# A change to a kernel

A Trainium2 kernel in raw Bass. Each change is traced through the code before it is run; then its result is given, and at the end why.

## The inputs

From the reference program:

~~~python
kernel_name = 'mk_flamingo_gated_d2_seqx_r4_6a0ac6'
~~~

The reference program's inputs, by name, type and shape:

~~~text
x: float32 [8, 512, 256]
ctx_1024: float32 [8, 512, 256]
mask_Bx1xS2_if1: int32 [8, 1, 512]
g_xattn: float32 [2]
g_ffn: float32 [2]
L0_xattn_wq: float32 [256, 256]
L0_xattn_bq: float32 [256]
L0_xattn_wk: float32 [256, 256]
L0_xattn_bk: float32 [256]
L0_xattn_wv: float32 [256, 256]
L0_xattn_bv: float32 [256]
L0_xattn_wo: float32 [256, 256]
L0_xattn_bo: float32 [256]
L0_ffn_wg: float32 [256, 8]
L0_ffn_fc1_w: float32 [8, 1024, 256]
L0_ffn_fc1_b: float32 [8, 1024]
L0_ffn_fc2_w: float32 [8, 1024, 256]
L0_ffn_fc2_b: float32 [8, 256]
L0_ffn_ln_gamma: float32 [256]
L0_ffn_ln_beta: float32 [256]
L1_xattn_q_map: float32 [256, 256]
L1_xattn_k_map: float32 [256, 256]
L1_xattn_v_map: float32 [256, 256]
L1_xattn_output_map: float32 [256, 256]
L1_ffn_weight: float32 [256, 256]
L1_ffn_bias: float32 [256]
~~~

## The kernel

This version passes the check below. Parts that the changes do not touch are left out, as marked.

~~~python
from contextlib import ExitStack
import concourse.bass as bass
from concourse import mybir
F32 = mybir.dt.float32
BF16 = mybir.dt.bfloat16
F32R = mybir.dt.float32r
I32 = mybir.dt.int32
ACT = mybir.ActivationFunctionType
ALU = mybir.AluOpType
AX = mybir.AxisListType
ds = bass.ds
P = 128
B, SEQ, D = 8, 512, 256
TPB = SEQ // P
NT = B * TPB
N = B * SEQ
KD = D // P
H, DH = 16, 16
G, HG = 4, 4
E, FF = 8, 1024
KF = FF // P
CAP = 2 * int(1.25 * ((N + E - 1) // E))
ZROWS = 2 * N // (P * B)
SLOTS = E * CAP // P
CHUNK = 5 * P
NCH = CAP // CHUNK
TILES = CHUNK // P
WIDE = CHUNK // 2
VW = DH + 1
TERM_ROWS = 3 * DH
HALF = P // 2
CENTRE = HALF - 4, HALF + 4
MAX_ROWS = HALF - 2, HALF + 2
FIRST_ROW = 0, HALF + 4
FP8_MAX = 448.0
HI, LO = range(2)
# ... lines 37 to 42 left out
        self.rows = self.ctx.enter_context(S.nc.sbuf_tensor(f"values{l}", [P, NT, H, VW], F32))
# ... lines 44 to 68 left out
        self.sem, self.k = sem, 0
    def up(self):
        self.k += 1
        return self.sem
def build(nc, a, out, stop=99):
    ctx = ExitStack()
    with ctx:
        S = Shared()
        S.nc, S.a, S.out, S.w = nc, a, out, {}
        S.sem = lambda name: ctx.enter_context(nc.semaphore(name))
        S.stage_sems, S.sems_ctx = [], ExitStack()
        def sb(name, shape, dt=F32):
            return ctx.enter_context(nc.sbuf_tensor(name, shape, dt))
# ... lines 82 to 84 left out
        S.X = sb("X", [P, NT, D])
        S.BIG = sb("BIG", [P, NT, D])
        S.ident = sb("ident", [P, P])
        S.identb = sb("identb", [P, P], BF16)
        S.onesb = sb("onesb", [P, P], BF16)
        S.triu = sb("triu", [P, P], BF16)
        S.rank8 = sb("rank8", [P, E])
        S.half = sb("half", [P, TPB])
        S.tg = sb("tg", [P, 4])
        S.w0 = sb("w0", [P, 4, KD, D])
# ... lines 95 to 103 left out
        S.b1T = sb("b1T", [P, E * KF])
        S.idx = sb("idx", [P, 2, NT])
        S.gate = sb("gate", [P, 2, NT])
        S.logit = sb("logit", [P, NT, E])
        S.slot_get = sb("slot_get", [P, SLOTS], I32)
        S.slot_put = sb("slot_put", [P, SLOTS], I32)
        S.amax = sb("amax", [P, B])
        S.wscale, S.wrscale = sb("wscale", [P, 1]), sb("wrscale", [P, 1])
        S.wquant = sb("wquant", [P, KD, D], BF16)
        S.qs = [dram(f"qs{l}", (H, 2, DH, N)) for l in range(2)]
        S.ks = [dram(f"ks{l}", (H, 2, DH, N)) for l in range(2)]
        S.key_centre = [dram(f"key_centre{l}", (8, N)) for l in range(2)]
        S.query_centre = dram("query_centre", (8, SEQ))
        S.outs = [dram(f"outs{l}", (B * G, HG, 32, SEQ)) for l in range(2)]
        S.normed = dram("normed", (N, D))
        S.ytok = dram("ytok", (E * CAP + 2 * N, D))
# ... lines 120 to 135 left out
    for sem in S.stage_sems:
        e.sem_clear(sem)
    S.stage_sems = []
def centre_rows(S):
    rows = S.BIG[0:B, 6 * TPB:8 * TPB, :].bitcast(F32R).rearrange("b (n t) d -> b n (t d)", n=4)
    return rows[:, 0:2, :], rows[:, 2, :], rows[:, 3, :]
def mask_buffer(S, b):
    first = 5 * TPB + (b % 2) * KD
# ... lines 144 to 153 left out
    def __init__(self, S, sb, sem, n="", sets=2):
        self.S, self.sets = S, sets
# ... lines 156 to 159 left out
        self.stated, self.agg, self.vard, self.powed, self.normed = (
            sem(f"{x}{n}") for x in ("stated", "agg", "vard", "powed", "normed"))
# ... lines 162 to 205 left out
EARLY_GROUPS = 3
UNITS = 2 * TPB
AHEAD = 2 * UNITS - 2
COLS = HG * TPB
ROUNDS_AHEAD = UNITS // 2 - 1
BLOCK = 32
# ... lines 212 to 216 left out
        self.S, self.l, self.ctx = S, l, ExitStack()
        sb = lambda name, shape, dt=F32: self.ctx.enter_context(S.nc.sbuf_tensor(f"i{l}_{name}", shape, dt))
# ... lines 219 to 221 left out
        spare = S.logit[:, :, :].rearrange("p t x -> p (t x)").rearrange("p (n c) -> p n c", c=COLS)
# ... lines 223 to 227 left out
        self.ld = [S.sem(f"i{l}_ld{j}") for j in range(EARLY_GROUPS)]
# ... lines 229 to 254 left out
        at = slice(HALF * hh, HALF * (hh + 1))
        mm = e.matmul(banks[hh], q[at, p, t * P:(t + 1) * P], k[at, p, :], start=True, stop=True)
# ... lines 257 to 264 left out
        last = e.tensor_reduce(nmax[:, :].rearrange("p (x y t) -> p x y t", x=2, y=2)[:, hh, p, t:t + 1], banks[hh],
                               AX.X, ALU.max, negate=True)
# ... lines 267 to 272 left out
    rows = q[MAX_ROWS[0]:MAX_ROWS[1], :, :].bitcast(F32).rearrange("s p (t i c) -> s (p t) i c", i=P // BLOCK, c=BLOCK)
# ... lines 274 to 278 left out
        self.made, self.taken, self.parted, self.turned, self.moved = (
            sem(f"ahead_{x}") for x in ("made", "taken", "parted", "turned", "moved"))
# ... lines 281 to 305 left out
    at = slice(b * SEQ, (b + 1) * SEQ)
# ... lines 307 to 316 left out
        out, src = moves[m]
        e.dma_start(out.bitcast(F32), src).then_inc(count, 16)
def dims_first(w, to):
    flat = w.rearrange("p k c -> p (k c)")
# ... lines 321 to 327 left out
    def __init__(self, sem, name, dst, full, parts, stored, steps=1):
        self.name, self.dst, self.full, self.parts, self.stored, self.steps = name, dst, full, parts, stored, steps
        self.depth = len(parts)
        self.done, self.taken, self.high, self.low = (sem(f"{x}_{name}") for x in ("done", "taken", "high", "low"))
# ... lines 332 to 354 left out
def project_values(e, out, w, src, which=range(TPB)):
    rows = as_tokens(out)
# ... lines 357 to 369 left out
    S.values = values = Values(S, 0)
    S.inputs = inputs = Inputs(S, 0)
    ctx, sb, ps, sem = scope(S, "p")
# ... lines 373 to 389 left out
        pC, pH = ps("pC", [P, KD, SEQ]), ps("pH", [P, KD, SEQ])
        pJ = [ps(f"pJ{j}", [P, KD, SEQ]) for j in range(2)]
        ahead = Ahead(inputs, (pC, pH), sem)
        one, counted = sem("one"), sem("counted")
        S.ld_c, S.ld_x = [sem(f"first_c{j}") for j in range(2)], [sem(f"ld_x{j}") for j in range(3)]
        S.ld_m, S.ld_small = [sem(f"ld_m{j}") for j in range(2)], sem("ld_small")
        ld_raw = {j: sem(f"ld_raw_{j}") for j in ("k0", "v0", "q0")}
        ld_mask, ld_g, ld_bias, ld_last = sem("ld_mask"), sem("ld_g"), sem("ld_bias"), sem("ld_last")
        id0, idd, tr, ev, vc, widened, biased = (sem(x) for x in ("id0", "idd", "tr", "ev", "vc", "widened", "biased"))
        ld_c = [sem(f"ld_c{j}", keep=True) for j in range(2)]
        ld, st = sem("ld"), sem("st")
# ... lines 401 to 418 left out
        def columns(bank):
            return bank.rearrange("p (k c) -> p k c", k=KD)
# ... lines 421 to 720 left out
EARLY_BATCHES = 6
SCALED_AHEAD = 3
EARLY, LATE = range(2)
class Division:
    ROWS = slice(0, EARLY_BATCHES * H), slice(EARLY_BATCHES * H, B * H)
    def __init__(self, S, l):
        self.S, self.ctx = S, ExitStack()
        sb = lambda name, shape, dt=F32: self.ctx.enter_context(S.nc.sbuf_tensor(f"d{l}_{name}", shape, dt))
# ... lines 729 to 732 left out
        self.inverted, self.high, self.low, self.picked, self.spread, self.scaled = (
            S.sem(f"d{l}_{x}") for x in ("inverted", "high", "low", "picked", "spread", "scaled"))
# ... lines 735 to 748 left out
        rows = self.ROWS[part]
# ... lines 750 to 752 left out
        rows = self.S.BIG[:, b * TPB + k * KD:b * TPB + (k + 1) * KD, :].rearrange("p t d -> p (t d)")
# ... lines 754 to 761 left out
        rows = self.ROWS[EARLY] if b < EARLY_BATCHES else slice(0, P)
# ... lines 763 to 767 left out
def attention(S, l):
    nc = S.nc
    S.division = division = Division(S, l)
    ctx, sb, ps, sem = scope(S, f"a{l}")
    U = UNITS
# ... lines 773 to 791 left out
        ld = [sem(f"ld{j}", keep=True) for j in range(G)]
# ... lines 793 to 1005 left out
def turn(e, S, out, src):
    for k in range(KD):
        for t in range(TPB):
            last = e.transpose(out[:, k, t * P:(t + 1) * P], src[:, t, k * P:(k + 1) * P], S.ident[:, :])
    return last
def apply_weight(e, out, srcT, w):
    for t in range(TPB):
        for k in range(KD):
            last = e.matmul(out[:, t, :], srcT[:, k, t * P:(t + 1) * P], w[:, k, :], start=(k == 0), stop=(k == KD - 1))
    return last
def over_tiles(v, n=TPB):
    return v[:, :].rearrange("p (o d) -> p o d", o=1).broadcast_to([P, n, D])
def output_product(e, S, out, b, w):
    for t in range(TPB):
        for k in range(KD):
            last = e.matmul(out[:, t, :], attended(S, b, k, t), w[:, k, :], start=(k == 0), stop=(k == KD - 1))
    return last
def route(S):
    nc, division = S.nc, S.division
    ctx, sb, ps, sem = scope(S, "r")
    with ctx:
        hT = [S.inputs.room[:, j, :].rearrange("p (k t) -> p k t", k=KD) for j in range(2)]
        nb = Norm(S, sb, sem)
        nb.use_shift(sb, sem)
        pH = ps("pH", [P, KD, SEQ])
        pY = [ps(f"pY{j}", [P, TPB, D]) for j in range(2)]
        pL = ps("pL", [P, NT, E])
# ... lines 1033 to 1039 stand in the diff
            return pH if late < 0 else pY[late % 2][:, :, :].rearrange("p t d -> p (t d)").rearrange("p (k q) -> p k q", k=KD)
        def take_turned(b, e, copy, taken):
            e.wait_ge(trh, b + 1)
            if b >= 2:
                e.wait_ge(ld, b - 1)
            copy(hT[b % 2], turned(b)[:, :, :]).then_inc(taken, 1)
        with nc.Block() as block:
            @block.tensor
            def _(e):
                def spread(b, k):
                    e.wait_ge(division.scaled, b * KD + k)
                    division.spread_rows(e, pD, b, k)
                def output(b):
                    e.wait_ge(division.scaled, (b + 1) * KD)
                    if b >= 2:
                        e.wait_ge(upd, b - 1)
                    output_product(e, S, pY[b % 2], b, S.w["wo0"]).then_inc(yd, 1)
                def turn_normed(b):
                    nb.wait(e, b)
                    if b <= LAST_OUTPUT + 1:
                        if b:
                            e.wait_ge(hte, b)
# ... lines 1062 to 1120 left out
            def _(e):
                for i in range(B):
                    x = S.X[:, tiles(i), :]
                    e.wait_ge(yd, i + 1)
                    e.scalar_tensor_tensor(out=x, in0=pY[i % 2][:, :, :], scalar=S.tg[:, 0:1], in1=x,
                                           op0=ALU.mult, op1=ALU.add).then_inc(upd, 1)
                    if i and i + SCALED_AHEAD - 1 < B:
                        division.scale(e, pD, i + SCALED_AHEAD - 1, 1)
                    e.wait_ge(upd, i + 1)
# ... lines 1130 to 1134 left out
                        division.invert(e, LATE)
                    if i == 1:
                        division.cut_low(e, LATE)
                    if i + SCALED_AHEAD < B:
                        division.scale(e, pD, i + SCALED_AHEAD, 0)
# ... lines 1140 to 1146 stand in the diff
def place(S):
    nc = S.nc
# ... lines 1149 to 1185 stand in the diff
                                        key_hot[qq % 2][:, m, :, :].rearrange("p s c -> p (s c)"),
                                        start=(qq == 0 and m == 0), stop=(qq == QUARTERS - 1 and m == QT - 1))
# ... lines 1188 to 1337 stand in the diff
        self.S, self.ctx = S, ExitStack()
        sb = lambda name, shape, dt=F32: self.ctx.enter_context(S.nc.sbuf_tensor(f"fc_{name}", shape, dt))
        parts = lambda name, shape: [sb(f"{name}_{p}", shape, F32R) for p in ("hi", "lo")]
        self.raw = sb("raw", [P, KF, D])
        self.w1T = [parts(f"w1T{x}", [P, KD, FF]) for x in range(2)]
        self.w2 = [sb(f"w2{x}", [P, KF, 2, D], F32R) for x in range(2)]
        self.turned = self.ctx.enter_context(S.nc.psum_tensor("fc_turned", [P, 4, P], F32))
        self.ldw1, self.ldw2, self.trw, self.wte, self.w2e = (
            S.sem(f"fc_{x}") for x in ("ldw1", "ldw2", "trw", "wte", "w2e"))
    def first_raw(self, raw):
        self.raw_of_first = raw
    def raw_fc1(self, n):
        return self.raw if n else self.raw_of_first
    def load_fc1(self, e, n):
        if n:
            e.wait_ge(self.w2e, n * 2 * self.GROUPS)
        e.dma_start(self.raw_fc1(n)[:, :, :], self.S.a["L0_ffn_fc1_w"][ds(n, 1), :, :].rearrange("o (j p) d -> p (o j) d", p=P)
                    ).then_inc(self.ldw1, 16)
    def load_fc2(self, e, n):
        if n:
            e.wait_ge(self.trw, (n + 1) * self.GROUPS)
        e.dma_start(self.raw[:, :, :], self.S.a["L0_ffn_fc2_w"][ds(n, 1), :, :].rearrange("o (j p) d -> p (o j) d", p=P)
                    ).then_inc(self.ldw2, 16)
    def turn_fc1(self, e, n, x, w):
        m, k, j0 = n * self.GROUPS + w, w // 2, (w % 2) * 4
        if w == 0:
            if past((n + 1) * 16):
                e.wait_ge(self.ldw1, (n + 1) * 16)
        if m:
            e.wait_ge(self.wte, m * 2)
        for j in range(4):
            last = e.transpose(self.turned[:, j, :], self.raw_fc1(n)[:, j0 + j, k * P:(k + 1) * P], self.S.ident[:, :])
        last.then_inc(self.trw, 1)
# ... lines 1371 to 1376 left out
    def take_fc1_high(self, e, n, x, w):
        m, k, j0 = n * self.GROUPS + w, w // 2, (w % 2) * 4
        e.wait_ge(self.trw, m + 1)
        if m:
            e.wait_ge(self.wte, 2 * m)
        e.activation(self.w1T[x][HI][:, k, j0 * P:(j0 + 4) * P], self.turned[:, :, :], ACT.Copy).then_inc(self.wte, 1)
    def take_fc1_low(self, e, n, x, w):
        m, k, j0 = n * self.GROUPS + w, w // 2, (w % 2) * 4
        e.wait_ge(self.wte, 2 * m + 1)
        e.tensor_tensor(self.w1T[x][LO][:, k, j0 * P:(j0 + 4) * P], self.turned[:, :, :],
                        self.w1T[x][HI][:, k, j0 * P:(j0 + 4) * P], ALU.subtract).then_inc(self.wte, 1)
    def cut_fc2_high(self, e, n, x, w):
        m, at = n * self.GROUPS + w, slice(2 * w, 2 * w + 2)
        if w == 0:
            e.wait_ge(self.ldw2, (n + 1) * 16)
        if m:
            e.wait_ge(self.w2e, 2 * m)
        e.activation(self.w2[x][:, at, HI, :], self.raw[:, at, :], ACT.Copy).then_inc(self.w2e, 1)
    def cut_fc2_low(self, e, n, x, w):
        m, at = n * self.GROUPS + w, slice(2 * w, 2 * w + 2)
        e.wait_ge(self.w2e, 2 * m + 1)
        e.tensor_tensor(self.w2[x][:, at, LO, :], self.raw[:, at, :], self.w2[x][:, at, HI, :], ALU.subtract).then_inc(self.w2e, 1)
    def cut_fc2(self, e, n, x, w):
        if w == 0:
            if past((n + 1) * 16):
                e.wait_ge(self.ldw2, (n + 1) * 16)
        at = slice(2 * w, 2 * w + 2)
        cut(e, self.w2[x][:, at, HI, :], self.w2[x][:, at, LO, :], self.raw[:, at, :], self.w2e,
            2 * (n * self.GROUPS + w))
def cut(e, hi, lo, src, count, before):
    e.tensor_copy(hi, src).then_inc(count, 1)
    if past(before + 1):
        e.wait_ge(count, before + 1)
    e.tensor_tensor(lo, src, hi, ALU.subtract).then_inc(count, 1)
def late_context(S):
    return S.w0[:, 0:2, :, :].rearrange("p a k d -> p (a k) d")
def experts(S):
    nc, a = S.nc, S.a
    ctx, sb, ps, sem = scope(S, "e")
    with ctx:
        parts = lambda name, shape: [sb(f"{name}_{p}", shape, F32R) for p in ("hi", "lo")]
        b2 = sb("b2", [P, D])
        rowsT = [parts(f"rowsT{j}", [P, KD, CHUNK]) for j in range(2)]
# ... lines 1420 to 1431 stand in the diff
        S.yst = yst = sem("yst", keep=True)
        fc, WG = S.fc, S.fc.GROUPS
        w1T, w2, turned = fc.w1T, fc.w2, fc.turned
        CHUNKS, STEPS = E * NCH, E * NCH * KF
        ROW_GROUPS = (0, 2), (2, 4), (4, 5)
# ... lines 1437 to 1439 left out
        with nc.Block() as block:
            @block.sync
            def _(e):
                e.dma_start(b2[:, :], a["L0_ffn_fc2_b"][0:1, :].broadcast_to([P, D])).then_inc(ldb, 16)
                for n in range(1, E):
                    fc.load_fc2(e, n)
                    if n + 1 < E:
                        fc.load_fc1(e, n + 1)
                    e.wait_ge(ye, n * NCH * TILES)
                    e.dma_start(b2[:, :], a["L0_ffn_fc2_b"][n:n + 1, :].broadcast_to([P, D])).then_inc(ldb, 16)
# ... lines 1450 to 1453 left out
            def _(e):
                def turn_rows(m, g):
# ... lines 1456 to 1460 left out
                    for k in range(KD):
                        for t in range(t0, t1):
                            last = e.transpose(turned[:, 2 * k + t - t0, :], rows[:, t, k * P:(k + 1) * P], S.ident[:, :])
                    last.then_inc(trr, 1)
                def hidden(s):
# ... lines 1466 to 1469 left out
                    for h in range(2):
# ... lines 1471 to 1474 left out
                        for k in range(KD):
                            for n_pass, (pl, pr) in enumerate(PASSES):
                                mm = e.matmul(pH[h][:, 0:WIDE], w1T[x][pl][:, k, f * P:(f + 1) * P],
# ... lines 1478 to 1522 left out
            def _(e):
                for s in range(STEPS):
# ... lines 1525 to 1532 left out
                    if s >= 3:
                        done = s - 3
# ... lines 1535 to 1541 left out
            def _(e):
# ... lines 1543 to 1548 left out
                def take_output(m):
                    def first(t):
# ... lines 1551 to 1556 left out
                    for t in range(TILES):
                        if t + 1 < TILES:
                            first(t + 1)
                        e.wait_ge(summed, m * TILES + t + 1)
                        e.tensor_tensor(y[:, t, :], pY[t][:, HI, :], y[:, t, :], ALU.add).then_inc(ye, 1)
                for g in range(len(ROW_GROUPS)):
                    take_rows(0, g)
                for s in range(STEPS + SKEW):
                    m, f = s // KF, s % KF
                    n = m // NCH
                    if s < STEPS:
                        if f in WEIGHT_STEPS and n + 1 < E:
                            w = WEIGHT_STEPS.index(f)
                            if m % NCH == 0:
                                fc.take_fc1(e, n + 1, (n + 1) % 2, w)
                            else:
                                fc.cut_fc2(e, n + 1, (n + 1) % 2, w)
                        if f in ROW_STEPS and m + 1 < CHUNKS:
                            take_rows(m + 1, ROW_STEPS.index(f))
                    if f == SKEW - 1 and m:
                        take_output(m - 1)
                    if s < STEPS:
                        e.wait_ge(hi, s + 1)
                        e.tensor_tensor(hid[s % 3][LO][:, :], full[s % 2][:, :], hid[s % 3][HI][:, :], ALU.subtract
# ... lines 1581 to 1602 stand in the diff
                        e.indirect_dma_start(S.ytok[:, :], bass.IndirectOffsetOnAxis(ap=S.slot_put[:, c:c + 1], axis=0),
                                             y[:, t, :], None).then_inc(yst, 16)
    fc.ctx.close()
def project_column(e, out, w, src, t):
    for k in range(KD):
        last = e.matmul(out[:, t, :], w[:, k, t * P:(t + 1) * P], src[:, k, :], start=(k == 0), stop=(k == KD - 1))
    return last
def project_whole(e, out, w, src):
    for t in range(KD):
        last = project_column(e, out, w, src, t)
    return last
def combine(S):
    nc = S.nc
    S.values = values = Values(S, 1)
    S.inputs = inputs = Inputs(S, 1)
    ctx, sb, ps, sem = scope(S, "c")
    with ctx:
        last = EARLY_GROUPS - 1
# ... lines 1621 to 1631 left out
        pC, pK = ps("pC", [P, KD, SEQ]), ps("pK", [P, KD, SEQ])
# ... lines 1633 to 1637 left out
        counted, turned_c, taken_c, v_done, v_taken, q_done, q_high, q_low = (sem(x) for x in (
            "counted", "turned_c", "taken_c", "v_done", "v_taken", "q_done", "q_high", "q_low"))
        got = [[sem(f"got{j}{kk}", keep=True) for kk in range(2)] for j in range(2)]
        added, centred, upd, trh, hte = (sem(x) for x in ("added", "centred", "upd", "trh", "hte"))
# ... lines 1642 to 1853 left out
    ctx, sb, ps, sem = scope(S, "m")
# ... lines 1855 to 1860 left out
        yd, upd, maxed, wtr, wte = (sem(x) for x in ("yd", "upd", "maxed", "wtr", "wte"))
# ... lines 1862 to 1932 left out
    ctx, sb, ps, sem = scope(S, "q")
    with ctx:
        am, scale, rscale, inv1, inv, floor = (sb(x, [P, 1]) for x in ("am", "scale", "rscale", "inv1", "inv", "floor"))
        top, kept, rec, factor, ones = sb("top", [1, 1]), sb("kept", [1, 1]), sb("rec", [1, 1]), sb("factor", [1, 1]), sb("ones", [1, P])
# ... lines 1937 to 2108 left out
~~~

## The check

Each version is built for the chip and then run in the instruction-level simulator with its race detector on. The run must end, and the outputs must be finite and agree with the reference within bounds. A version can fail by a data race, a semaphore race, a deadlock, NaN or inf, wrong values, a read of memory that it has not written, or a refusal by the build. The simulator fills memory that was never written with NaN and refuses most reads of bytes that still belong to an earlier tile.

## Change 1, to the kernel above

~~~diff
--- before.py
+++ after.py
@@ -1033,7 +1033,7 @@
         pD = ps("pD", [P, SEQ])
         zeros, zeroed, cleared = sb("zeros", [P, ZROWS, D]), sem("zeroed"), sem("cleared")
         kept = sem("kept")
-        yd, upd, trh, hte, hte_late, ld, lkept = (sem(x) for x in ("yd", "upd", "trh", "hte", "hte_late", "ld", "lkept"))
+        yd, upd, trh, hte, hte_late, ld = (sem(x) for x in ("yd", "upd", "trh", "hte", "hte_late", "ld"))
         LAST_OUTPUT, ON_VECTOR = B - SCALED_AHEAD - 1, B - 2
         def turned(b):
             late = b - LAST_OUTPUT - 2
@@ -1140,7 +1140,7 @@
                 for b in range(ON_VECTOR, B):
                     take_turned(b, e, e.tensor_copy, hte_late)
                 e.wait_ge(ld, B)
-                e.tensor_copy(S.logit[:, :, :], pL[:, :, :]).then_inc(lkept, 1)
+                e.tensor_copy(S.logit[:, :, :], pL[:, :, :])
     S.division.ctx.close()
     S.inputs.ctx.close()
     S.values.ctx.close()
@@ -1149,37 +1149,62 @@
     ctx, sb, ps, sem = scope(S, "l")
     QUARTERS, QT = 4, NT // 2
     sem = lambda name, keep=True: S.sem(f"l_{name}")
-    S.fc = ExpertWeights(S)
+    S.fc = fc = ExpertWeights(S)
+    S.gathered = [S.sem(f"e_gathered{j}") for j in range(2)]
     with ctx:
-        S.onehot = sb("onehot", [P, 2 * E, NT], BF16)
-        tot = sb("tot", [P, 2 * E, NT])
-        scan = [S.w[w][:, :, :].rearrange("p k (x t) -> p (k x) t", t=NT) for w in ("wq0", "wk0")]
+        onehot = sb("onehot", [P, 2 * E, NT], BF16)
+        chosen_of = [onehot[:, kk * E:(kk + 1) * E, :].rearrange("p x t -> p t x") for kk in range(2)]
         loc = sb("loc", [P, 2 * E, NT])
-        mine = sb("mine", [P, 2 * E, NT])
         sel, keep, at, t2, t3, c0, c1, place_of, key = (sb(x, [P, 2, NT]) for x in (
             "sel", "keep", "at", "t2", "t3", "c0", "c1", "place_of", "key"))
-        count, countb, partition = sb("count", [P, P]), sb("countb", [P, P], BF16), sb("partition", [P, 1])
+        count, countb, partition = sb("count", [P, P]), sb("countb", [P, P], BF16), sb("partition", [P, 2])
         unused, other = sb("unused", [P, SLOTS]), sb("other", [P, 3 * NT])
         held, lost, second, spare, token = (sb(x, [P, SLOTS]) for x in ("held", "lost", "second", "spare", "token"))
+        c0_wide = [S.w0[:, 2 * j:2 * j + 2, :, :].rearrange("p a k d -> p (a k d)").bitcast(BF16).rearrange("p (t q) -> p t q", q=P)
+                   for j in range(2)]
+        raw_first = sb("raw_first", [P, KF, D])
+        fc.first_raw(raw_first)
+        spare_rows = raw_first[:, :, :].rearrange("p j d -> p (j d)").bitcast(BF16).rearrange("p (t c) -> p t c", c=P)
+        key_wide = [spare_rows[:, n * SLOTS // P:(n + QT) * SLOTS // P, :].rearrange("p t c -> p (t c)").rearrange(
+            "p (t s) -> p t s", s=SLOTS) for n in (0, QT)]
+        tile_of = sb("tile_of", [P, NT, SLOTS], BF16)
         c0_hot = [sb(f"c0_hot{j}", [P, QT, P], BF16) for j in range(2)]
         key_hot = [sb(f"key_hot{j}", [P, QT, 2, SLOTS], BF16) for j in range(2)]
-        S.fc.first_raw(sb("raw_first", [P, KF, D]))
+        tile_ids = sb("tile_ids", [P, NT])
         lmax, lsum, rsum, gs, gc, gr = (sb(x, [P, NT]) for x in ("lmax", "lsum", "rsum", "gs", "gc", "gr"))
-        less, ex, score, is_top, rank = (sb(x, [P, NT, E]) for x in ("less", "ex", "score", "is_top", "rank"))
-        top, topr = sb("top", [P, 2, NT]), sb("topr", [P, 2, NT])
-        pC, pT = ps("pC", [P, 2 * E, NT]), ps("pT", [P, 2 * E, NT])
+        less, ex = (sb(x, [P, NT, E]) for x in ("less", "ex"))
+        rest = less
+        is_top, rank = (loc[:, kk * E:(kk + 1) * E, :].rearrange("p x t -> p (x t)").rearrange("p (t x) -> p t x", x=E) for kk in range(2))
+        top, topr, score = (sb(x, [P, 2, NT]) for x in ("top", "topr", "score"))
+        earlier, totals = sb("earlier", [P, NT], BF16), sb("totals", [P, 2 * E], BF16)
+        before = sb("before", [P, 2 * E, NT], BF16)
+        pC, pT = ps("pC", [P, 2 * E, NT]), ps("pT", [P, 2 * E])
         pS = ps("pS", [P, 2, SLOTS])
-        mm, ramps, vc, exd, chosen, scaled, marked, built, slotted = (sem(x) for x in (
-            "mm", "ramps", "vc", "exd", "chosen", "scaled", "marked", "built", "slotted"))
+        first_turned = [ps(f"turned{w}", [P, 4, P]) for w in range(fc.GROUPS - 1)] + [fc.turned]
+        counted, prefixed, ramps, vc, chosen, scalar_done, marked, built, slotted, tabled = (sem(x) for x in (
+            "counted", "prefixed", "ramps", "vc", "chosen", "scalar_done", "marked", "built", "slotted", "tabled"))
+        PLACED, KEYED, TABLED = 3, 1, 2
+        first_part = lambda w: (slice(None), w // 2, slice((w % 2) * 4 * P, ((w % 2) * 4 + 4) * P))
+        quarter = lambda qq: (qq // 2, slice(qq % 2 * QT, (qq % 2 + 1) * QT))
         with nc.Block() as block:
             @block.tensor
             def _(e):
-                e.wait_ge(chosen, 1)
-                flat = S.onehot[:, :, :].rearrange("p e t -> p (e t)")
-                e.matmul(pC[:, :, :].rearrange("p e t -> p (e t)"), S.triu[:, :], flat, start=True, stop=True).then_inc(mm, 1)
-                e.matmul(pT[:, :, :].rearrange("p e t -> p (e t)"), S.onesb[:, :], flat, start=True, stop=True).then_inc(mm, 1)
+                e.wait_ge(fc.ldw1, 16)
+                for w in range(fc.GROUPS):
+                    for j in range(4):
+                        last = e.transpose(first_turned[w][:, j, :], fc.raw_of_first[:, (w % 2) * 4 + j, w // 2 * P:(w // 2 + 1) * P],
+                                           S.ident[:, :])
+                    last.then_inc(fc.trw, 1)
+                for kk in range(2):
+                    e.wait_ge(chosen, kk + 1)
+                    for x in range(kk * E, (kk + 1) * E):
+                        last = e.matmul(pT[0:NT, x:x + 1], onehot[:, x, :], S.onesb[:, 0:1], start=True, stop=True)
+                    last.then_inc(counted, 1)
+                flat = lambda v: v.rearrange("p e t -> p (e t)")
+                e.matmul(flat(pC[:, :, :]), S.triu[:, :], flat(onehot[:, :, :]), start=True, stop=False)
+                e.wait_ge(prefixed, 3)
+                e.matmul(flat(pC[:, :, :]), S.onesb[0:NT, :], flat(before[0:NT, :, :]), start=False, stop=True).then_inc(counted, 1)
                 for qq in range(QUARTERS):
-                    S.fc.turn_fc1(e, 0, 0, qq)
                     e.wait_ge(built, qq + 1)
                     for m in range(QT):
                         last = e.matmul(pS[:, :, :].rearrange("p s c -> p (s c)"), c0_hot[qq % 2][:, m, :],
@@ -1188,150 +1213,190 @@
                     last.then_inc(slotted, 1)
             @block.sync
             def _(e):
-                S.fc.load_fc1(e, 0)
-                S.fc.load_fc2(e, 0)
-                S.fc.load_fc1(e, 1)
+                fc.load_fc1(e, 0)
+                fc.load_fc2(e, 0)
+                fc.load_fc1(e, 1)
             @block.scalar
             def _(e):
                 e.wait_ge(vc, 2)
-                e.activation(ex[:, :, :], less[:, :, :], ACT.Exp).then_inc(exd, 1)
-                for w in range(S.fc.GROUPS):
-                    S.fc.take_fc1_high(e, 0, 0, w)
-                    S.fc.cut_fc2_high(e, 0, 0, w)
+                e.activation(ex[:, :, :], less[:, :, :], ACT.Exp).then_inc(scalar_done, 1)
+                for w in range(fc.GROUPS):
+                    e.wait_ge(fc.trw, w + 1)
+                    e.activation(fc.w1T[0][HI][first_part(w)], first_turned[w][:, :, :], ACT.Copy).then_inc(fc.wte, 1)
+                e.wait_ge(fc.ldw2, 16)
+                for w in range(fc.GROUPS):
+                    e.activation(fc.w2[0][:, 2 * w:2 * w + 2, HI, :], fc.raw[:, 2 * w:2 * w + 2, :], ACT.Copy).then_inc(fc.w2e, 1)
+                e.wait_ge(tabled, KEYED)
+                for qq in range(QUARTERS):
+                    kk, t = quarter(qq)
+                    if qq >= 2:
+                        e.wait_ge(marked, 2 * (qq - 1))
+                    for src, wide, n in ((key, key_wide, SLOTS), (c0, c0_wide, P)):
+                        v = src[:, kk, t]
+                        e.activation(wide[qq % 2][:, :, :], v.rearrange("p (t o) -> p t o", o=1).broadcast_to(
+                            [P, QT, n]), ACT.Copy).then_inc(scalar_done, 1)
             @block.vector
             def _(e):
                 c = Chain(vc)
                 each_expert = lambda v: v.rearrange("p (t o) -> p t o", o=1).broadcast_to([P, NT, E])
+                each_tile = lambda v: v.rearrange("p (o x) -> p o x", o=1)
+                ranks = each_tile(S.rank8[:, :]).broadcast_to([P, NT, E])
+                def done():
+                    e.wait_ge(c.sem, c.k)
                 e.tensor_reduce(lmax[:, :], S.logit[:, :, :], AX.X, ALU.max).then_inc(c.up(), 1)
-                e.wait_ge(c.sem, c.k)
+                done()
                 e.tensor_tensor(less[:, :, :], S.logit[:, :, :], each_expert(lmax[:, :]), ALU.subtract).then_inc(c.up(), 1)
-                e.wait_ge(exd, 1)
+                done()
+                e.scalar_tensor_tensor(out=rank[:, :, :], in0=less[:, :, :], scalar=0.0, in1=ranks,
+                                       op0=ALU.is_equal, op1=ALU.mult).then_inc(c.up(), 1)
+                done()
+                e.tensor_reduce(topr[:, 0, :], rank[:, :, :], AX.X, ALU.max).then_inc(c.up(), 1)
+                done()
+                e.tensor_tensor(chosen_of[0], ranks, each_expert(topr[:, 0, :]), ALU.is_equal).then_inc(chosen, 1)
+                e.wait_ge(scalar_done, 1)
+                e.wait_ge(chosen, 1)
+                e.scalar_tensor_tensor(out=rest[:, :, :], in0=chosen_of[0], scalar=-2.0, in1=ex[:, :, :],
+                                       op0=ALU.mult, op1=ALU.add).then_inc(c.up(), 1)
+                done()
+                e.tensor_reduce(top[:, 1, :], rest[:, :, :], AX.X, ALU.max).then_inc(c.up(), 1)
+                done()
+                e.tensor_tensor(is_top[:, :, :], rest[:, :, :], each_expert(top[:, 1, :]), ALU.is_equal).then_inc(c.up(), 1)
+                done()
+                e.tensor_tensor(rank[:, :, :], is_top[:, :, :], ranks, ALU.mult).then_inc(c.up(), 1)
+                done()
+                e.tensor_reduce(topr[:, 1, :], rank[:, :, :], AX.X, ALU.max).then_inc(c.up(), 1)
+                done()
+                e.tensor_tensor(chosen_of[1], ranks, each_expert(topr[:, 1, :]), ALU.is_equal).then_inc(chosen, 1)
+                e.wait_ge(counted, 1)
+                e.tensor_copy(totals[0:NT, 0:E], pT[0:NT, 0:E]).then_inc(c.up(), 1)
+                over_tile = lambda v, n: v.rearrange("p (x o) -> p x o", o=1).broadcast_to([NT, n, NT])
+                masks = each_tile(earlier[0:NT, :]).broadcast_to([NT, E, NT])
+                e.wait_ge(ramps, 7)
+                done()
+                e.tensor_tensor(before[0:NT, 0:E, :], masks, over_tile(totals[0:NT, 0:E], E), ALU.mult).then_inc(prefixed, 1)
+                e.tensor_reduce(top[:, 0, :], ex[:, :, :], AX.X, ALU.max).then_inc(c.up(), 1)
+                e.wait_ge(counted, 2)
+                e.tensor_copy(totals[0:NT, E:2 * E], pT[0:NT, E:2 * E]).then_inc(c.up(), 1)
+                done()
+                e.tensor_tensor(before[0:NT, E:2 * E, :], masks, over_tile(totals[0:NT, E:2 * E], E), ALU.mult).then_inc(prefixed, 1)
+                e.wait_ge(prefixed, 2)
+                e.tensor_tensor(before[0:NT, E:2 * E, :], before[0:NT, E:2 * E, :], over_tile(totals[0:NT, 0:E], E), ALU.add
+                                ).then_inc(prefixed, 1)
+                e.tensor_scalar(S.idx[:, :, :], topr[:, :, :], -1.0, float(E), ALU.mult, ALU.add).then_inc(c.up(), 1)
                 e.tensor_reduce(lsum[:, :], ex[:, :, :], AX.X, ALU.add).then_inc(c.up(), 1)
-                e.wait_ge(c.sem, c.k)
-                e.reciprocal(rsum[:, :], lsum[:, :]).then_inc(c.up(), 1)
-                e.wait_ge(c.sem, c.k)
-                e.tensor_tensor(score[:, :, :], ex[:, :, :], each_expert(rsum[:, :]), ALU.mult).then_inc(c.up(), 1)
-                e.wait_ge(c.sem, c.k)
-                for kk in range(2):
-                    e.tensor_reduce(top[:, kk, :], score[:, :, :], AX.X, ALU.max).then_inc(c.up(), 1)
-                    e.wait_ge(c.sem, c.k)
-                    e.tensor_tensor(is_top[:, :, :], score[:, :, :], each_expert(top[:, kk, :]), ALU.is_equal).then_inc(c.up(), 1)
-                    e.wait_ge(c.sem, c.k)
-                    ranks = S.rank8[:, :].rearrange("p (o x) -> p o x", o=1).broadcast_to([P, NT, E])
-                    e.tensor_tensor(rank[:, :, :], is_top[:, :, :], ranks, ALU.mult).then_inc(c.up(), 1)
-                    e.wait_ge(c.sem, c.k)
-                    e.tensor_reduce(topr[:, kk, :], rank[:, :, :], AX.X, ALU.max).then_inc(c.up(), 1)
-                    e.wait_ge(c.sem, c.k)
-                    e.tensor_tensor(is_top[:, :, :], ranks, each_expert(topr[:, kk, :]), ALU.is_equal).then_inc(c.up(), 1)
-                    e.wait_ge(c.sem, c.k)
-                    ins = e.tensor_copy(S.onehot[:, kk * E:(kk + 1) * E, :].rearrange("p x t -> p t x"), is_top[:, :, :])
-                    if kk == 0:
-                        ins.then_inc(c.up(), 1)
-                        e.scalar_tensor_tensor(out=score[:, :, :], in0=is_top[:, :, :], scalar=-2.0, in1=score[:, :, :],
-                                                     op0=ALU.mult, op1=ALU.add).then_inc(c.up(), 1)
-                        e.wait_ge(c.sem, c.k)
-                    else:
-                        ins.then_inc(chosen, 1)
-                e.tensor_scalar(S.idx[:, :, :], topr[:, :, :], -1.0, float(E), ALU.mult, ALU.add).then_inc(c.up(), 1)
-                e.tensor_tensor(gs[:, :], top[:, 0, :], top[:, 1, :], ALU.add).then_inc(c.up(), 1)
-                e.wait_ge(c.sem, c.k)
-                e.tensor_scalar(gc[:, :], gs[:, :], 1.1920929e-07, None, ALU.max).then_inc(c.up(), 1)
-                e.wait_ge(c.sem, c.k)
-                e.reciprocal(gr[:, :], gc[:, :]).then_inc(c.up(), 1)
-                e.wait_ge(c.sem, c.k)
-                e.tensor_tensor(S.gate[:, :, :], top[:, :, :],
-                                      gr[:, :].rearrange("p (o t) -> p o t", o=1).broadcast_to([P, 2, NT]), ALU.mult).then_inc(c.up(), 1)
-                e.wait_ge(chosen, 1)
-                e.wait_ge(mm, 2)
-                e.tensor_copy(tot[:, :, :], pT[:, :, :]).then_inc(c.up(), 1)
-                e.wait_ge(c.sem, c.k)
-                src = tot
-                for n, d in enumerate((1, 2, 4, 8, 16)):
-                    dst = scan[n % 2]
-                    e.tensor_tensor(dst[:, :, d:NT], src[:, :, d:NT], src[:, :, 0:NT - d], ALU.add).then_inc(c.up(), 1)
-                    e.tensor_copy(dst[:, :, 0:d], src[:, :, 0:d]).then_inc(c.up(), 1)
-                    e.wait_ge(c.sem, c.k)
-                    src = dst
-                e.tensor_tensor(loc[:, :, :], src[:, :, :], tot[:, :, :], ALU.subtract).then_inc(c.up(), 1)
-                e.wait_ge(c.sem, c.k)
-                e.tensor_tensor(mine[:, :, :], loc[:, :, :], pC[:, :, :], ALU.add).then_inc(c.up(), 1)
-                e.wait_ge(c.sem, c.k)
-                e.tensor_tensor(mine[:, E:2 * E, :], mine[:, E:2 * E, :],
-                                      src[:, 0:E, NT - 1:NT].broadcast_to([P, E, NT]), ALU.add).then_inc(c.up(), 1)
-                e.wait_ge(c.sem, c.k)
-                e.tensor_tensor(loc[:, :, :], mine[:, :, :], S.onehot[:, :, :], ALU.mult).then_inc(c.up(), 1)
-                e.wait_ge(c.sem, c.k)
-                for kk in range(2):
-                    e.tensor_reduce(sel[:, kk, :], loc[:, kk * E:(kk + 1) * E, :].rearrange("p x t -> p t x"), AX.X, ALU.add).then_inc(c.up(), 1)
-                e.wait_ge(c.sem, c.k)
+                e.wait_ge(counted, PLACED)
+                e.tensor_tensor(loc[:, :, :], pC[:, :, :], onehot[:, :, :], ALU.mult).then_inc(c.up(), 1)
+                done()
+                e.tensor_reduce(sel[:, :, :], loc[:, :, :].rearrange("p (k x) t -> p k t x", k=2), AX.X, ALU.add).then_inc(c.up(), 1)
+                done()
+                e.tensor_scalar(t2[:, :, :], sel[:, :, :], 1.0 / P, -(P + 1) / (2.0 * P), ALU.mult, ALU.add).then_inc(c.up(), 1)
                 e.tensor_scalar(at[:, :, :], sel[:, :, :], -1.0, None, ALU.add).then_inc(c.up(), 1)
-                e.wait_ge(c.sem, c.k)
-                e.tensor_scalar(t2[:, :, :], at[:, :, :], 1.0 / P, -(P - 1) / (2.0 * P), ALU.mult, ALU.add).then_inc(c.up(), 1)
-                e.tensor_scalar(keep[:, :, :], at[:, :, :], float(CAP), None, ALU.is_lt).then_inc(c.up(), 1)
-                e.wait_ge(c.sem, c.k)
+                e.tensor_scalar(keep[:, :, :], sel[:, :, :], float(CAP + 1), None, ALU.is_lt).then_inc(c.up(), 1)
+                done()
                 e.tensor_scalar(t3[:, :, :], t2[:, :, :], 1.5 * 2.0 ** 23, None, ALU.add).then_inc(c.up(), 1)
-                e.wait_ge(c.sem, c.k)
+                done()
                 e.tensor_scalar(c1[:, :, :], t3[:, :, :], -1.5 * 2.0 ** 23, None, ALU.add).then_inc(c.up(), 1)
-                e.wait_ge(c.sem, c.k)
+                done()
+                e.scalar_tensor_tensor(out=place_of[:, :, :], in0=S.idx[:, :, :], scalar=float(CAP // P), in1=c1[:, :, :],
+                                       op0=ALU.mult, op1=ALU.add).then_inc(c.up(), 1)
                 e.scalar_tensor_tensor(out=c0[:, :, :], in0=c1[:, :, :], scalar=-float(P), in1=at[:, :, :],
                                        op0=ALU.mult, op1=ALU.add).then_inc(c.up(), 1)
-                e.scalar_tensor_tensor(out=place_of[:, :, :], in0=S.idx[:, :, :], scalar=float(CAP // P), in1=c1[:, :, :],
-                                       op0=ALU.mult, op1=ALU.add).then_inc(c.up(), 1)
-                e.wait_ge(c.sem, c.k)
+                done()
                 e.scalar_tensor_tensor(out=key[:, :, :], in0=place_of[:, :, :], scalar=1.0, in1=keep[:, :, :],
-                                       op0=ALU.add, op1=ALU.mult).then_inc(c.up(), 1)
-                e.wait_ge(ramps, 5)
-                e.wait_ge(c.sem, c.k)
+                                       op0=ALU.add, op1=ALU.mult).then_inc(tabled, 1)
+                each_gate = lambda v: v.rearrange("p (o t) -> p o t", o=1).broadcast_to([P, 2, NT])
+                e.reciprocal(rsum[:, :], lsum[:, :]).then_inc(c.up(), 1)
+                done()
+                e.tensor_tensor(score[:, :, :], top[:, :, :], each_gate(rsum[:, :]), ALU.mult).then_inc(c.up(), 1)
+                done()
+                e.tensor_tensor(gs[:, :], score[:, 0, :], score[:, 1, :], ALU.add).then_inc(c.up(), 1)
+                done()
+                e.tensor_scalar(gc[:, :], gs[:, :], 1.1920929e-07, None, ALU.max).then_inc(c.up(), 1)
+                done()
+                e.reciprocal(gr[:, :], gc[:, :]).then_inc(c.up(), 1)
+                done()
+                e.tensor_tensor(S.gate[:, :, :], score[:, :, :], each_gate(gr[:, :]), ALU.mult).then_inc(c.up(), 1)
+                done()
+                e.tensor_tensor(S.gate[:, :, :], S.gate[:, :, :], keep[:, :, :], ALU.mult).then_inc(c.up(), 1)
+                columns = lambda first, n: each_tile(countb[:, first:first + n]).broadcast_to([P, QT, n])
                 for qq in range(QUARTERS):
-                    kk, j = qq // 2, qq % 2
+                    j = qq % 2
+                    e.wait_ge(scalar_done, 2 * qq + 2)
                     if qq >= 2:
                         e.wait_ge(slotted, qq - 1)
-                    for m in range(QT):
-                        t = qq % 2 * QT + m
-                        e.tensor_scalar(c0_hot[j][:, m, :], countb[:, :], c0[:, kk, t:t + 1], None, ALU.is_equal).then_inc(marked, 1)
-                        e.tensor_scalar(key_hot[j][:, m, 0, :], countb[:, 1:SLOTS + 1], key[:, kk, t:t + 1],
-                                        float(kk * NT + t + 1), ALU.is_equal, ALU.mult).then_inc(marked, 1)
-                    e.wait_ge(marked, (qq + 1) * 2 * QT)
-                    e.tensor_scalar(key_hot[j][:, :, 1, :], key_hot[j][:, :, 0, :], 0.0, partition[:, 0:1],
+                    e.tensor_tensor(key_hot[j][:, :, 0, :], columns(1, SLOTS), key_wide[j][:, :, :], ALU.is_equal).then_inc(marked, 1)
+                    e.wait_ge(scalar_done, 2 * qq + 3)
+                    e.tensor_tensor(c0_hot[j][:, :, :], columns(0, P), c0_wide[j][:, :, :], ALU.is_equal).then_inc(marked, 1)
+                    e.wait_ge(marked, 2 * qq + 1)
+                    e.tensor_tensor(key_hot[j][:, :, 0, :], key_hot[j][:, :, 0, :], tile_of[:, quarter(qq)[1], :], ALU.mult
+                                    ).then_inc(c.up(), 1)
+                    done()
+                    e.wait_ge(marked, 2 * qq + 2)
+                    e.tensor_scalar(key_hot[j][:, :, 1, :], key_hot[j][:, :, 0, :], 0.0, partition[:, qq // 2:qq // 2 + 1],
                                     ALU.is_gt, ALU.mult).then_inc(built, 1)
-                    S.fc.take_fc1_low(e, 0, 0, qq)
-                e.tensor_tensor(S.gate[:, :, :], S.gate[:, :, :], keep[:, :, :], ALU.mult).then_inc(c.up(), 1)
                 e.wait_ge(slotted, QUARTERS)
                 e.tensor_copy(held[:, :], pS[:, 0, :]).then_inc(c.up(), 1)
-                e.wait_ge(c.sem, c.k)
+                done()
                 e.scalar_tensor_tensor(out=token[:, :], in0=held[:, :], scalar=float(P), in1=pS[:, 1, :],
                                        op0=ALU.mult, op1=ALU.add).then_inc(c.up(), 1)
                 e.scalar_tensor_tensor(out=lost[:, :], in0=held[:, :], scalar=0.0, in1=other[:, 0:SLOTS],
                                        op0=ALU.is_equal, op1=ALU.mult).then_inc(c.up(), 1)
-                e.tensor_scalar(second[:, :], held[:, :], float(NT), -float(N), ALU.is_gt, ALU.mult).then_inc(c.up(), 1)
+                e.tensor_scalar(second[:, :], pS[:, 1, :], P - 0.5, -float(P), ALU.is_gt, ALU.mult).then_inc(c.up(), 1)
+                done()
+                e.tensor_tensor(lost[:, :], lost[:, :], second[:, :], ALU.add).then_inc(c.up(), 1)
+                done()
+                e.scalar_tensor_tensor(out=S.slot_get[:, :], in0=token[:, :], scalar=-float(P), in1=lost[:, :],
+                                       op0=ALU.add, op1=ALU.add).then_inc(tabled, 1)
                 e.scalar_tensor_tensor(out=spare[:, :], in0=held[:, :], scalar=0.0, in1=unused[:, :],
                                        op0=ALU.is_equal, op1=ALU.mult).then_inc(c.up(), 1)
-                e.wait_ge(c.sem, c.k)
-                e.tensor_tensor(lost[:, :], lost[:, :], second[:, :], ALU.add).then_inc(c.up(), 1)
+                done()
+                e.scalar_tensor_tensor(out=spare[:, :], in0=second[:, :], scalar=-(N - P) / P, in1=spare[:, :],
+                                       op0=ALU.mult, op1=ALU.add).then_inc(c.up(), 1)
+                done()
                 e.scalar_tensor_tensor(out=S.slot_put[:, :], in0=token[:, :], scalar=float(E * CAP - P), in1=spare[:, :],
                                        op0=ALU.add, op1=ALU.add).then_inc(c.up(), 1)
-                e.wait_ge(c.sem, c.k)
-                e.scalar_tensor_tensor(out=S.slot_get[:, :], in0=token[:, :], scalar=-float(P), in1=lost[:, :],
-                                       op0=ALU.add, op1=ALU.add).then_inc(c.up(), 1)
+                e.wait_ge(fc.w2e, fc.GROUPS)
+                for w in range(fc.GROUPS):
+                    rows = slice(2 * w, 2 * w + 2)
+                    e.tensor_tensor(fc.w2[0][:, rows, LO, :], fc.raw[:, rows, :], fc.w2[0][:, rows, HI, :], ALU.subtract
+                                    ).then_inc(fc.w2e, 1)
+                e.wait_ge(fc.wte, fc.GROUPS)
+                for w in range(fc.GROUPS):
+                    e.tensor_tensor(fc.w1T[0][LO][first_part(w)], first_turned[w][:, :, :], fc.w1T[0][HI][first_part(w)], ALU.subtract
+                                    ).then_inc(fc.wte, 1)
             @block.gpsimd
             def _(e):
                 e.iota(count[:, :], pattern=[[1, P]], base=0, channel_multiplier=0,
                        allow_small_or_imprecise_dtypes=True).then_inc(ramps, 1)
-                e.iota(partition[:, :], pattern=[[1, 1]], base=0, channel_multiplier=1,
+                e.iota(partition[:, :], pattern=[[P, 2]], base=0, channel_multiplier=1,
                        allow_small_or_imprecise_dtypes=True).then_inc(ramps, 1)
                 e.iota(unused[:, :], pattern=[[P, SLOTS]], base=P - E * CAP, channel_multiplier=1,
                        allow_small_or_imprecise_dtypes=True).then_inc(ramps, 1)
                 e.iota(other[:, :], pattern=[[0, 3], [P, NT]], base=P, channel_multiplier=1,
                        allow_small_or_imprecise_dtypes=True).then_inc(ramps, 1)
-                e.wait_ge(ramps, 4)
+                e.iota(tile_ids[:, :], pattern=[[1, NT]], base=1, channel_multiplier=0,
+                       allow_small_or_imprecise_dtypes=True).then_inc(ramps, 1)
+                e.affine_select(out=earlier[:, :], in_=S.onesb[:, 0:NT], compare_op=ALU.is_ge, fill=0.0,
+                                base=-1, pattern=[[1, NT]], channel_multiplier=-1).then_inc(ramps, 1)
+                e.wait_ge(ramps, 6)
                 e.tensor_copy(countb[:, :], count[:, :]).then_inc(ramps, 1)
+                e.tensor_copy(tile_of[:, :, :], tile_ids[:, :].rearrange("p (t o) -> p t o", o=1).broadcast_to([P, NT, SLOTS])
+                              ).then_inc(ramps, 1)
                 recycle(S, e)
                 for w in ("gamma_b", "beta_b"):
-                    e.tensor_scalar(S.w[w][:, :], S.w[w][:, :], S.tg[:, 2:3], None, ALU.mult).then_inc(scaled, 1)
-                for w in range(S.fc.GROUPS):
-                    S.fc.cut_fc2_low(e, 0, 0, w)
+                    e.tensor_scalar(S.w[w][:, :], S.w[w][:, :], S.tg[:, 2:3], None, ALU.mult)
+                e.wait_ge(tabled, TABLED)
+                gather_rows(S, e, 0)
     S.sems_ctx.close()
     S.sems_ctx = ExitStack()
+def gather_rows(S, e, m):
+    for t in range(TILES):
+        c = m * TILES + t
+        e.indirect_dma_start(expert_rows(S)[:, t, :], None, S.normed[:, :],
+                             bass.IndirectOffsetOnAxis(ap=S.slot_get[:, c:c + 1], axis=0)
+                             ).then_inc(S.gathered[0 if t < 2 else 1], 16)
+def expert_rows(S):
+    return S.w0[:, :, :, :].rearrange("p a k d -> p (a k) d")[:, 0:TILES, :]
 class ExpertWeights:
     GROUPS = 4
     def __init__(self, S):
@@ -1420,12 +1485,12 @@
         full = [sb(f"full{q}", [P, CHUNK]) for q in range(2)]
         hid = [parts(f"hid{j}", [P, CHUNK]) for j in range(3)]
         y = sb("y", [P, TILES, D])
-        rows = S.w0[:, :, :, :].rearrange("p a k d -> p (a k) d")[:, 0:TILES, :]
+        rows = expert_rows(S)
         pH = [ps(f"pH{j}", [P, SEQ]) for j in range(2)]
         pY = [ps(f"pY{t}", [P, 2, D]) for t in range(TILES)]
         ldb = sem("ldb")
         S.first_context = sem("first_context")
-        ldr = [sem(f"ldr{j}", keep=True) for j in range(2)]
+        ldr = S.gathered
         shifted = sem("shifted")
         trr, rte, up, act, hi, lo, used, down, summed, ye = (sem(x) for x in (
             "trr", "rte", "up", "act", "hi", "lo", "used", "down", "summed", "ye"))
@@ -1581,22 +1646,15 @@
                                         ).then_inc(lo, 1)
             @block.gpsimd
             def _(e):
-                def gather_rows(m):
-                    for t in range(TILES):
-                        c = m * TILES + t
-                        e.indirect_dma_start(rows[:, t, :], None, S.normed[:, :],
-                                             bass.IndirectOffsetOnAxis(ap=S.slot_get[:, c:c + 1], axis=0)
-                                             ).then_inc(ldr[0 if t < 2 else 1], 16)
-                gather_rows(0)
                 e.wait_ge(trr, 3)
-                gather_rows(1)
+                gather_rows(S, e, 1)
                 for m in range(CHUNKS):
                     if m < B:
                         x = S.X[:, tiles(m), :]
                         e.tensor_tensor(x, x, over_tiles(S.w["beta_b"]), ALU.add).then_inc(shifted, 1)
                     if m + 2 < CHUNKS:
                         e.wait_ge(trr, 3 * (m + 2))
-                        gather_rows(m + 2)
+                        gather_rows(S, e, m + 2)
                     for t in range(TILES):
                         c = m * TILES + t
                         e.wait_ge(ye, c + 1)
~~~

### Trace

1. The diff by hunk.
- route: `lkept` is dropped; the copy `pL` to `S.logit` no longer increments.
- place, buffers: new `onehot`, `earlier`, `totals`, `before`, `tile_of`, `tile_ids`, `raw_first`; `partition` is [P, 2]. Aliases: `rest = less`, `is_top`/`rank` on `loc`, `c0_wide` on `S.w0`, `key_wide` on `raw_first`. PSUM: `pT` [P, 16], three new `first_turned`. New semaphores `counted, prefixed, scalar_done, tabled, S.gathered`.
- Tensor: all fc1 transposes first, then count and prefix matmuls.
- Scalar: inlined HI copies, broadcast copies into `key_wide`, `c0_wide`.
- Vector: top-2, prefix, one-hot build, slot tables, LO parts.
- GpSimd: two more ramps, `tile_of`, `gather_rows(S, e, 0)`.
- experts: `ldr = S.gathered`; first gather removed.

2. Constants. NT=32, E=8, CAP=2*640=1280, SLOTS=80, QT=16, TILES=5, GROUPS=4. PSUM in place: `pC` 512 fp32 (one bank), `pT` 64 B, `pS` 640 B, three `turned` of 2 KiB, `fc_turned` 2 KiB. That is seven tensors, at most seven banks of eight. `scope` is left out, so whether `ps` rounds to a bank is not visible.

3. Shapes of the aliases. `S.w0[:, 2j:2j+2]` holds 1024 fp32, 2048 bf16, [P, 16, 128], equal to [P, QT, P]. `raw_first` is 4096 bf16, 32 rows of 128. `key_wide[0]` takes rows 0:10 and `key_wide[1]` rows 16*80/128=10 to 20; each is 1280 = 16*80 elements. In bounds and disjoint.

4. `ramps` by hand. GpSimd increments: `count` 1, `partition` 2, `unused` 3, `other` 4, `tile_ids` 5, `earlier` 6. Then `e.wait_ge(ramps, 6)`, `countb` 7, and the `tile_of` copy 8. The only Vector wait is `e.wait_ge(ramps, 7)`. In the passing code the Vector waited for 5 of 5 increments, the full count; here it waits for 7 of 8.

5. Who reads `tile_of`? Vector: `e.tensor_tensor(key_hot[j][:, :, 0, :], key_hot[j][:, :, 0, :], tile_of[:, quarter(qq)[1], :], ALU.mult)`, first at qq=0. Value 7 can be reached with the `tile_of` copy, the instruction issued last, still running, so this wait does not cover it. Does another chain order it? After the copy GpSimd runs `recycle(S, e)`, two `tensor_scalar` that now increment nothing, `wait_ge(tabled, 2)` and the gathers, which increment `S.gathered` only. In place no engine waits on `S.gathered`. The Vector's other waits before the read are `scalar_done`, `counted`, `chosen`, `prefixed`, `marked`, `vc`. Scalar waits on `vc`, `trw`, `ldw2`, `tabled`, `marked`; Tensor on `ldw1`, `chosen`, `prefixed`, `built`. None of these is raised by GpSimd. The 2560-element write of `tile_of` and the Vector read have nothing between them: a data race on every schedule, however early the copy happens to end.

6. Does value 7 itself name one increment? `countb` and `tile_of` are issued back to back with no wait. The Trainium skill (GPSIMD Engine Reference) says each Q7 core takes its instructions in order and an instruction completes when all eight cores are done, so `countb` supplies 7. The wait is sound for `countb` and `earlier`, and short only for `tile_of`.

7. `key_wide` overwrites `raw_first`, which the transposes read. Scalar waits `fc.trw` 1..4 before its HI copies; `trw`=4 rides on the last transpose, and the Trainium skill (PSUM — Partial Sum Buffer) states that matmuls complete in program order. The `key_wide` writes come later on the Scalar queue, so `e.wait_ge(fc.trw, w + 1)` at w=3 closes it. `load_fc1(e, 1)` writes `fc.raw` after `w2e` >= 8: four Scalar HI plus four Vector LO increments, which is the full count.

8. `rest = less`. Exp on Scalar reads `less`; Vector overwrites it after `wait_ge(scalar_done, 1)`. Only Exp can give 1, since later increments sit behind `tabled` >= 1. The Vector read of `less` for `rank` ends at the following `done()`. Closed by those two waits.

9. `pT`. Tensor writes columns 0:8 after `chosen` 1 (`counted`=1), and columns 8:16 after `chosen` 2. Vector increments `chosen` to 2, waits `counted` >= 1 and copies `pT[0:NT, 0:E]`. At that moment Tensor may be writing `pT[0:NT, 8:16]`: same bank, same quadrant (partitions 0 to 31), different bytes, no wait between. The Trainium skill (PSUM — Partial Sum Buffer) says two engines in one bank and quadrant collide even at different addresses. This is a second fault of the same kind, and it comes earlier in the Vector stream than step 5. Each count matmul has start=True and never accumulates, so the cleared bits do no harm.

10. `pC`. The triu matmul (start) follows the `chosen` 2 wait; the second waits `prefixed` >= 3, all three Vector increments, contracts over 32 rows of `before` and gives `counted`=3=PLACED. `totals` are at most 128, and sums at most 256, exact in bf16. The third `before` op adds first-choice totals of every tile, matching the old global offset. `loc` is overwritten after `counted` 3; its aliases `rank` and `is_top` were last read before earlier `done()` calls.

11. The quarter loop. `scalar_done`: Exp 1; qq=0 gives 2, 3; qq=3 gives 8, 9. Vector waits 2qq+2 and 2qq+3 match. Scalar at qq=2 waits `marked` >= 2, at qq=3 >= 4, the reads of the same wide buffer two trips back. Vector at qq=2 waits `slotted` >= 1 before rewriting `key_hot[0]`. `tabled` 1 follows the `done()` after `c0`. No cycle appears: Scalar's early waits rest on DMAs and transposes only.

12. Slot arithmetic. `held` = t+1, `pS[:, 1]` = p or p+128. For a second choice token = 128(t+1)+p+128, `second` = -128, so `slot_get` = 128t+p; `slot_put` gains 128+(4096-128) = N. Consistent.

13. `gather_rows(S, e, 0)` writes `S.w0` rows 0:5, under `c0_wide`. It waits `tabled` >= 2, which follows `slotted` 4, `built` 4 and `marked` 8, so every read of `c0_wide` is finished. `S.gathered` comes from `S.sem` as the kept place semaphores do; `recycle` is partly left out. The dropped `lkept` and `scaled` have no printed waits.

14. Space. Additions (`tile_of` 5 KiB, `before` 1 KiB) are offset by the removed `tot`, `mine`, `score`, `is_top`, `rank`; growth is small and the total cannot be formed.

15. Weighing. The unordered write and read of `tile_of` (wait for 7 of 8) is certain on every schedule. The `pT` bank overlap is possible and would be met earlier. Both are data races. Counts, shapes and values elsewhere close. The forecast is a data race reported in place.

Verdict before the run: it fails with a data race (chance of passing: 6 in 100).

### Result

The version failed with a data race.

~~~text
PsumBankConflict: PSUM bank conflict (core 0): DVE READ(l_pT) and the earlier PE WRITE(l_pT) both use PSUM bank 2, partitions 0-31, and nothing orders them: the earlier instruction is PE instruction #2835 and engine DVE is only synchronized with PE instructions through #2827.
Prior Instruction I-7720 :  PE Matmult out=[dt.float32@l_pT_set+15:[[16, 32], [1, 1]]] in=[dt.bfloat16@onesb_set:[[128, 128], [1, 1]], dt.bfloat16@l_onehot_set+480:[[512, 128], [1, 32]]] start_tensor_calc=True stop_tensor_calc=True tile_size=(128, 32) tile_position=(0, 0)  update:S[l_counted]++1
Current Instruction I-7851 : DVE TensorCopy wait:S[l_counted]>=1 out=[dt.bfloat16@l_totals_set:[[16, 32], [1, 8]]] in=[dt.float32@l_pT_set:[[16, 32], [1, 8]]]  update:S[l_vc]++1
~~~

## Trying a fix

Step 9 found it: `l_pT` bank 2, partitions 0-31; DVE I-7851 waits only `l_counted` 1 (PE #2827), while I-7720 (#2835) writes column 15 and raises 2. The first copy needs count 2. Step 5's `tile_of` race also needs mending: `ramps` 8 before the quarter loop.

~~~diff
--- before.py
+++ after.py
@@ -1268,9 +1268,9 @@
                 done()
                 e.tensor_tensor(chosen_of[1], ranks, each_expert(topr[:, 1, :]), ALU.is_equal).then_inc(chosen, 1)
-                e.wait_ge(counted, 1)
+                e.wait_ge(counted, 2)
                 e.tensor_copy(totals[0:NT, 0:E], pT[0:NT, 0:E]).then_inc(c.up(), 1)
                 over_tile = lambda v, n: v.rearrange("p (x o) -> p x o", o=1).broadcast_to([NT, n, NT])
                 masks = each_tile(earlier[0:NT, :]).broadcast_to([NT, E, NT])
-                e.wait_ge(ramps, 7)
+                e.wait_ge(ramps, 6)
                 done()
                 e.tensor_tensor(before[0:NT, 0:E, :], masks, over_tile(totals[0:NT, 0:E], E), ALU.mult).then_inc(prefixed, 1)
@@ -1319,4 +1319,5 @@
                 done()
                 e.tensor_tensor(S.gate[:, :, :], S.gate[:, :, :], keep[:, :, :], ALU.mult).then_inc(c.up(), 1)
+                e.wait_ge(ramps, 8)
                 columns = lambda first, n: each_tile(countb[:, first:first + n]).broadcast_to([P, QT, n])
                 for qq in range(QUARTERS):
~~~

`counted` 2 follows both groups of `pT` writes, and `chosen` 2 is already issued, so no cycle forms. `ramps` 6 covers `earlier`, and GpSimd raises 7 and 8 behind its own wait for 6; `ramps` 8 covers `countb` and `tile_of`. No space changes. The remaining risk is a hidden fault in the early gather, which reads `S.normed`, or in ordering that rests on left-out lines. Passing is more likely than not. Chance of passing: 79 in 100.

The patched version passed the check.

The run confirms that the build and the check accept the later `counted` wait and the moved `ramps` waits; it was not run on a chip. The patch cures the reported fault by ordering the first copy of `pT` after both matmul groups, which gives up the overlap of that copy and the first `before` product with the second group. `e.wait_ge(ramps, 8)` orders the `tile_of` read by the code, but no run tested that hunk alone.

## Why change 1 failed

The rule is in the message and in step 9: two engines in one bank and quadrant must be ordered even on disjoint columns. In the original kernel `e.wait_ge(mm, 2)` covered the one matmul into `pT` before the copy.

A chip would be harmed when the accesses overlap: the page named in step 9 reports `PSUM_COLLISION` and wrong reads (not run on a chip).

The trace in hindsight. Step 9 found the reported fault, but step 15 rested the forecast on both it and step 5's `tile_of` race, and called only the latter certain. The run never reported that race. It is real in the code, and the patched version closes it with `e.wait_ge(ramps, 8)`.

Step 15 is right that the `pT` overlap in time is only possible, but the missing order between the copy and the writes to columns 8 to 15 is as certain as the one of `tile_of`. Step 11 is false in "rest on DMAs and transposes only": Scalar's first wait is `e.wait_ge(vc, 2)`, raised by Vector; no cycle follows. Step 1 is false in calling `onehot` and `raw_first` new: the original kernel allocates both, and only their handles change. Step 14 is false in "growth is small": the printed buffers of `place` take 7168 bytes per partition less and 6628 more, so they shrink by 540 bytes.

Steps 2, 5, 13 and 14 rested on left-out lines. The result settles that PSUM and SBUF space sufficed for the build.

To carry over. When a change fills one PSUM tensor in two matmul groups and reads the first part after only the first group's increment, check whether the second group can be writing the same bank and quadrant. Disjoint columns do not separate the two engines; a wait for the last write, a separate quadrant or a separate bank does.
